# A change to a kernel

A Trainium2 kernel in raw Bass. Each change is traced through the code before it is run; then its result is given, and at the end why.

## The inputs

From the reference program:

~~~python
kernel_name = 'mk_conv_preact_d2_conv_nchw256_c097e9'
~~~

The reference program's inputs, by name, type and shape:

~~~text
x: float32 [4, 256, 64, 64]
L0_conv_cfc: float32 [256, 2]
L0_conv_theta_w: float32 [128, 256]
L0_conv_theta_b: float32 [128]
L0_conv_phi_w: float32 [128, 256]
L0_conv_phi_b: float32 [128]
L0_conv_g_w: float32 [128, 256]
L0_conv_g_b: float32 [128]
L0_conv_out_w: float32 [256, 128]
L0_conv_out_b: float32 [256]
L1_conv_w_qkv: float32 [768, 256]
L1_conv_w_out: float32 [256, 256]
L1_conv_b_out: float32 [256]
L1_conv_g: float32 [256]
~~~

## The kernel

This version passes the check below. Parts that the changes do not touch are left out, as marked.

~~~python
from contextlib import ExitStack
import concourse.bass as bass
from concourse import mybir
ALU = mybir.AluOpType
ACT = mybir.ActivationFunctionType
F32 = mybir.dt.float32
F32R = mybir.dt.float32r
AX = mybir.AxisListType
P = 128
N, C, L = 4, 256, 4096
KT = C // P
CH = C // 2
CK = 512
NCK = L // CK
QT = CK // P
NQ = 4
QW = L // NQ
JQ = QW // P
JT = L // P
GROUPS = 32
GC = C // GROUPS
PIECES = 4
EPS_GN = 1e-5
EPS_STD = 1e-5
EPS_LN = 1e-5
HEADS, DH = 8, 32
C_CFC0, C_CFC1, C_THB, C_PHB, C_GB, C_OUTB, C_BOUT, C_LNG = 0, 2, 4, 5, 6, 7, 9, 11
N_PAR = 13
def nonlocal_block(nc, x, par, wth, wph, wg, wout, x1):
    ctx = ExitStack()
    with ctx:
        def sb(name, shape, dt=F32):
            return ctx.enter_context(nc.sbuf_tensor(name, shape, dt))
        def sem(name):
            return ctx.enter_context(nc.semaphore(name))
        probs = sb("probs", [P, QT * NQ, QW])
        phi_h = sb("phi_h", [P, L], F32R)
        phi_l = sb("phi_l", [P, L], F32R)
# ... lines 39 to 67 left out
        ab = sb("ab", [P, 3, KT])
        mx = sb("mx", [P, QT, NQ])
        nm = sb("nm", [P, QT])
        den = sb("den", [P, 2, QT, NQ])
        dsum = sb("dsum", [P, 2, QT])
        def of_phi(buf, i):
            return buf[:, i * KT * CK:(i + 1) * KT * CK].rearrange("p (k c) -> p k c", k=KT)
        def of_gT(buf, i):
            tiles = KT * QT
            return buf[:, i * tiles:(i + 1) * tiles, :].rearrange("p (k t) q -> p k (t q)", k=KT)
        def of_pT(buf, i):
            return buf[:, KT * i:KT * (i + 1), :]
# ... lines 80 to 85 left out
        psA = ctx.enter_context(nc.psum_tensor("psA", [P, 2, 2 * CK], F32))
        psT = ctx.enter_context(nc.psum_tensor("psT", [P, 3, CK], F32))
        psO = ctx.enter_context(nc.psum_tensor("psO", [P, CK], F32))
# ... lines 89 to 130 left out
        A_BLOCK = QT * NQ + 2
        A_IMG = NCK + NCK * A_BLOCK + 2
        def a_idx(n, b, t, c):
            return n * A_IMG + NCK + b * A_BLOCK + t * NQ + c
        def a_tail(n, b):
            behind_scores = 0 if isinstance(b, int) and b == NCK - 1 else QT * NQ
            return n * A_IMG + NCK + (b + 1) * A_BLOCK + behind_scores
        def read(uses):
            return uses + 2
        T_STAGE = JT + 1
        T_IMG = NCK * T_STAGE
        T_INV = JT
        assert T_STAGE % 3 == 0
        def t_base(n, b):
            return n * T_IMG + b * T_STAGE
        def used(uses):
            return uses + 3
        def turned(c):
            return psO[:, :] if c % 2 == 0 else psT[:, 1, :]
        def out_tile(k, has_th):
            return psA[:, 1, k * CK:(k + 1) * CK] if has_th else psA[:, k, 0:CK]
        def cell(par, t, q):
            return probs[:, (t * NQ + q) if par == 0 else (q * NQ + t), :]
        x_v = x.rearrange("n (k p) l -> n p k l", p=P)
        x1_v = x1.rearrange("n (k p) l -> n p k l", p=P)
        block = ctx.enter_context(nc.Block())
        @block.sync
        def _(sp):
# ... lines 159 to 166 left out
            def stage(n, b, has_th):
                sp.wait_ge(res_free, 16 * (n * NCK + b + 1))
                sp.dma_start(res[:], x_v[n, :, :, bass.ds(b * CK, CK)]).then_inc(res_loaded, 16)
                if has_th:
                    sp.wait_ge(th_mm, n * NCK + b + 2)
                    sp.dma_start(sq[:], x_v[n, :, :, bass.ds((b + 2) * CK, CK)]).then_inc(sq_loaded, 16)
                sp.wait_ge(a_used, read(a_tail(n, b) + 2))
                sp.dma_start(x1_v[n, :, :, bass.ds(b * CK, CK)], res[:]).then_inc(res_free, 16)
            def load_x(n):
                for k in range(KT):
                    sp.dma_start(xs[:, k, :], x_v[n, :, k, :]).then_inc(x_loaded, 16)
            def image(n, last):
# ... lines 179 to 182 left out
                if last:
                    sp.sem_inc(x_loaded, 16 * KT)
                else:
                    load_x(n + 1)
                with sp.Fori(0, (NCK - 2) // 2) as pair:
# ... lines 188 to 212 left out
            def carry(i):
                pool.tensor_tensor(tick[:, i:i + 1], ab[:, 0, 0:1], ab[:, 0, 0:1], ALU.add)
            def s_block(n, b):
                pool.wait_ge(sq_loaded, 16 * (n * NCK + b + 1))
                carry(0)
                for k in range(KT):
                    ins = pool.tensor_scalar(sq[:, k, :], sq[:, k, :], ab[:, 0, k:k + 1], ab[:, 1, k:k + 1],
                                             ALU.mult, ALU.add)
                ins.then_inc(sq_ready, 1)
            def s_chunk(n, c):
                cols = slice(c * CK, (c + 1) * CK)
                for k in range(KT):
                    ins = pool.tensor_scalar(xs[:, k, cols], xs[:, k, cols], ab[:, 0, k:k + 1], ab[:, 1, k:k + 1],
                                             ALU.mult, ALU.add)
                ins.then_inc(s_ready, 1)
            def stage(n, b, has_th):
                pool.wait_ge(res_loaded, 16 * (n * NCK + b + 1))
                carry(2)
                for k in range(KT):
                    ins = pool.tensor_scalar(res[:, k, :], res[:, k, :], ab[:, 2, k:k + 1], ab[:, 1, k:k + 1],
                                             ALU.mult, ALU.add)
                ins.then_inc(res_ready, 1)
                if has_th:
                    s_block(n, b + 2)
            def first_chunks(n):
                pool.wait_ge(ab_ready, n + 1)
                carry(1)
                s_chunk(n, 0)
                s_chunk(n, 1)
            first_chunks(0)
            with pool.Fori(0, N) as n:
                for c in range(2, NCK):
                    s_chunk(n, c)
                    if c == 3:
                        s_block(n, 0)
                s_block(n, 1)
                with pool.Fori(0, (NCK - 2) // 2) as pair:
                    for e in range(2):
                        stage(n, pair * 2 + e, True)
                stage(n, NCK - 2, False)
                stage(n, NCK - 1, False)
                first_chunks(n + 1)
        @block.tensor
        def _(pe):
            pe.wait_ge(consts, 3)
            pe.wait_ge(w_loaded, 80)
            def three_pass(out, lh, ll, rh, rl, start, stop):
                pe.matmul(out, lh, rh, start=start, stop=False)
                pe.matmul(out, ll, rh, start=False, stop=False)
                return pe.matmul(out, lh, rl, start=False, stop=stop)
            def theta(n, b, out):
                pe.wait_ge(sq_ready, n * NCK + b + 1)
                for k in range(KT):
                    ins = pe.matmul(out, wth_s[:, k, :], sq[:, k, :], start=(k == 0), stop=(k == KT - 1))
                ins.then_inc(th_mm, 1)
            def scores(n, b, t, c):
                pe.wait_ge(a_used, read(a_idx(n, b, t, c) - 1))
                for h in range(2):
                    cols = slice(c * QW + h * CK, c * QW + (h + 1) * CK)
                    q = slice(t * P, (t + 1) * P)
                    ins = three_pass(psA[:, c % 2, h * CK:(h + 1) * CK], th_h[:, q], th_l[:, q],
                                     phi_h[:, cols], phi_l[:, cols], True, True)
                ins.then_inc(scored, 1)
            def turn(n, b, e, par, j):
                base = t_base(n, b)
                if j % JQ == 0:
                    pe.wait_ge(exped, (n * NCK + b + 1) * QT * NQ - NQ + j // JQ + 1)
                pe.wait_ge(t_used, used(base + j - 2))
                for t in range(QT):
                    ins = pe.transpose(psT[:, j % 3, t * P:(t + 1) * P],
                                       cell(par, t, j // JQ)[:, (j % JQ) * P:(j % JQ + 1) * P], ident[:])
                ins.then_inc(t_ready, 1)
            def weigh(n, b, j):
                pe.wait_ge(t_used, used(t_base(n, b) + j + 1))
                s = j % 4
                ins = three_pass(psO[:, :], gT_h[:, j, :], gT_l[:, j, :], pT_h[:, s, :], pT_l[:, s, :],
                                 j == 0, j == JT - 1)
                if j == JT - 1:
                    ins.then_inc(pv_done, 1)
            def group_means(n):
                pe.wait_ge(step, n * STEPS + 3)
                pe.matmul(psA[:, 0, 0:2 * KT], grp[:], me[:].rearrange("p a k -> p (a k)"),
                          start=True, stop=True).then_inc(gp_done, 1)
            def stage(n, b, e, par, has_a, has_th):
                base = t_base(n, b)
                for j in range(1, JQ):
                    turn(n, b, e, par, j)
                    if j >= 2:
                        weigh(n, b, j - 2)
                for t in range(QT - 1):
                    for c in range(NQ):
                        if has_a:
                            scores(n, b + 1, t, c)
                        elif (t, c) == (1, 0):
                            group_means(n + 1)
                        for j in range(JQ * (t + 1) + 2 * c, JQ * (t + 1) + 2 * c + 2):
                            turn(n, b, e, par, j)
                            weigh(n, b, j - 2)
                pe.wait_ge(dg_ready, n * NCK + b + 1)
                pe.wait_ge(t_used, used(base + T_INV - 2))
                pe.matmul(psT[:, T_INV % 3, :], ones[:], dg_h[:].rearrange("p t q -> p (t q)"),
                          start=True, stop=False)
                pe.matmul(psT[:, T_INV % 3, :], ones[:], dg_l[:].rearrange("p t q -> p (t q)"),
                          start=False, stop=True).then_inc(t_ready, 1)
                if has_a:
                    scores(n, b + 1, QT - 1, 0)
                weigh(n, b, JT - 2)
                if has_a:
                    scores(n, b + 1, QT - 1, 1)
                    scores(n, b + 1, QT - 1, 2)
                weigh(n, b, JT - 1)
                if has_a:
                    scores(n, b + 1, QT - 1, 3)
                tail = a_tail(n, b)
                if has_th:
                    pe.wait_ge(a_used, read(tail - 1))
                    theta(n, b + 2, psA[:, 0, 0:CK])
                pe.wait_ge(t_used, used(base + T_INV + 1))
                for k in range(KT):
                    if has_th:
                        if k == 0:
                            pe.wait_ge(a_used, read(tail))
                    else:
                        pe.wait_ge(a_used, read(tail - 1 + k))
                    pe.matmul(out_tile(k, has_th), wout_s[:, k * P:(k + 1) * P], o_n[:],
                              start=True, stop=True).then_inc(out_mm, 1)
                    if has_a and k == (0 if has_th else 1):
                        turn(n, b + 1, 1 - e, 1 - par, 0)
            group_means(0)
            pe.wait_ge(wh_ready, 1)
            pe.wait_ge(wl_ready, 1)
            with pe.Fori(0, N) as n:
                for c in range(NCK + 1):
                    if c == 3:
                        theta(n, 0, psT[:, 0, :])
                    if c < NCK:
                        pe.wait_ge(sh_ready, n * NCK + c + 1)
                        pe.wait_ge(sl_ready, n * NCK + c + 1)
                        pe.wait_ge(a_used, read(n * A_IMG + c - 1))
                        for w_h, w_l, half, done in ((wg_h, wg_l, 1, g_mm), (wph_h, wph_l, 0, phi_mm)):
                            for k in range(KT):
                                ins = three_pass(psA[:, c % 2, half * CK:(half + 1) * CK], w_h[:, k, :], w_l[:, k, :],
                                                 s_h[c][:, k, :], s_l[c][:, k, :], k == 0, k == KT - 1)
                            ins.then_inc(done, 1)
                    if c >= 1:
                        pe.wait_ge(g_copied, n * NCK + c)
                        if c >= 3:
                            pe.wait_ge(gTl_ready, n * NCK + c - 2)
                        for t in range(QT):
                            ins = pe.transpose(turned(c - 1)[:, t * P:(t + 1) * P],
                                               probs[:, (c - 1) % 2, t * P:(t + 1) * P], ident[:])
                        ins.then_inc(g_turned, 1)
                pe.wait_ge(thl_ready, n + 1)
                for t in range(QT):
                    for c in range(NQ):
                        scores(n, 0, t, c)
                pe.wait_ge(gTl_ready, (n + 1) * NCK)
                pe.wait_ge(a_used, read(a_idx(n, 0, QT, 0) - 1))
                theta(n, 1, psA[:, 0, 0:CK])
                turn(n, 0, 0, 0, 0)
                with pe.Fori(0, (NCK - 2) // 2) as pair:
                    for e in range(2):
                        stage(n, pair * 2 + e, 0, e, True, True)
                stage(n, NCK - 2, 0, 0, True, False)
                stage(n, NCK - 1, 1, 1, False, False)
        @block.scalar
        def _(act):
            def exp(n, b, par, t, c):
                if c == 0:
                    act.wait_ge(negmax, (n * NCK + b) * QT + t + 1)
                act.activation(cell(par, t, c), cell(par, t, c), ACT.Exp, bias=nm[:, t:t + 1],
                               accum_out=den[:, par, t, c:c + 1]).then_inc(exped, 1)
            def gate_root(n, i):
                src, dst, func, scale, at = ((3, 4, ACT.Sqrt, 1.0, R1), (7, 8, ACT.Sqrt, 1.0, R2),
                                             (9, 10, ACT.Exp, -1.0, R3))[i]
                act.wait_ge(step, n * STEPS + at)
                act.activation(sm[:, dst, :], sm[:, src, :], func, scale=scale).then_inc(root, 1)
            def s_high(n, c):
                act.wait_ge(s_ready, n * NCK + c + 1)
                act.activation(s_h[c], xs[:, :, c * CK:(c + 1) * CK], ACT.Copy).then_inc(sh_ready, 1)
            def theta_h(n, b, src):
                act.wait_ge(th_mm, n * NCK + b + 1)
                act.activation(th_h[:], src, ACT.Identity,
                               bias=pr[:, C_THB:C_THB + 1]).then_inc(thh_ready, 1)
            def prob_h(n, b, e, j):
                act.wait_ge(t_ready, t_base(n, b) + j + 1)
                act.activation(pT_h[:, j % 4, :], psT[:, j % 3, :], ACT.Copy).then_inc(pTh_ready, 1)
            def stage(n, b, e, par, has_a, has_th):
                for j in range(JQ):
                    prob_h(n, b, e, j)
                    if j % 2 == 0 and j > 0:
                        exp(n, b, par, QT - 1, j // 2)
                for t in range(QT - 1):
                    for c in range(NQ):
                        if has_a and t >= 1:
                            exp(n, b + 1, 1 - par, t - 1, c)
                        for j in range(JQ * (t + 1) + 2 * c, JQ * (t + 1) + 2 * c + 2):
                            prob_h(n, b, e, j)
                        if not has_a and t == 1 and c >= 1:
                            gate_root(n + 1, c - 1)
                        if not has_a and t == 2 and c >= 2:
                            s_high(n + 1, c - 2)
                act.wait_ge(t_ready, t_base(n, b) + T_INV + 1)
                act.activation(rb[:], psT[:, T_INV % 3, :], ACT.Copy).then_inc(rb_ready, 1)
                if has_a:
                    for c in range(NQ):
                        exp(n, b + 1, 1 - par, QT - 2, c)
                    exp(n, b + 1, 1 - par, QT - 1, 0)
# ... lines 421 to 431 left out
            with act.Fori(0, N) as n:
# ... lines 433 to 448 left out
                for t in range(QT - 1):
                    for c in range(NQ):
                        exp(n, 0, 0, t, c)
                exp(n, 0, 0, QT - 1, 0)
# ... lines 453 to 459 left out
        def _(dve):
            tt, ts_ = dve.tensor_tensor, dve.tensor_scalar
            mean, var = mv[:, :, 0], mv[:, :, 1]
            def channel_stats(c, k):
                return dve.bn_stats(bst[:, k, bass.ds(c, 1), :].rearrange("p a s -> p (a s)"),
                                    xs[:, k, bass.ds(c * CK, CK)])
            def chunk_stats(c):
                channel_stats(c, 0)
                channel_stats(c, 1).then_inc(stats, 1)
            def gate(n, part):
                first = (0, 3, R1, R2, R3)[part]
                count = [first]
                def link(ins):
                    count[0] += 1
                    ins.then_inc(step, 1)
                    dve.wait_ge(step, n * STEPS + count[0])
# ... lines 476 to 495 left out
                    link(tt(sm[:, 6, :], sm[:, 0, :], sm[:, 5, :], ALU.mult))
                    link(ts_(sm[:, 7, :], sm[:, 6, :], L / (L - 1.0), EPS_STD, ALU.mult, ALU.add))
                    assert count[0] == R2
                elif part == 3:
                    link(tt(sm[:, 0, :], mean, gs[:, 0, :], ALU.subtract))
                    link(tt(sm[:, 1, :], sm[:, 0, :], sm[:, 5, :], ALU.mult))
                    link(tt(sm[:, 2, :], sm[:, 1, :], pr[:, C_CFC0:C_CFC0 + KT], ALU.mult))
                    dve.wait_ge(root, 3 * n + 2)
                    link(tt(sm[:, 6, :], sm[:, 8, :], pr[:, C_CFC1:C_CFC1 + KT], ALU.mult))
                    link(tt(sm[:, 9, :], sm[:, 2, :], sm[:, 6, :], ALU.add))
                    assert count[0] == R3
                else:
                    dve.wait_ge(root, 3 * n + 3)
                    link(ts_(sm[:, 11, :], sm[:, 10, :], 1.0, None, ALU.add))
                    link(dve.reciprocal(sm[:, 0, :], sm[:, 11, :]))
                    link(tt(ab[:, 0, :], sm[:, 0, :], sm[:, 5, :], ALU.mult))
                    link(ts_(ab[:, 2, :], ab[:, 0, :], 1.0, None, ALU.add))
                    dve.scalar_tensor_tensor(out=ab[:, 1, :], in0=gs[:, 0, :], scalar=-1.0, in1=ab[:, 0, :],
                                             op0=ALU.mult, op1=ALU.mult).then_inc(ab_ready, 1)
                    assert count[0] == STEPS
            def s_low(n, c):
                dve.wait_ge(sh_ready, n * NCK + c + 1)
                tt(s_l[c], xs[:, :, c * CK:(c + 1) * CK], s_h[c].bitcast(F32),
                   ALU.subtract).then_inc(sl_ready, 1)
            def evac(n, b, par, t, c):
                dve.wait_ge(scored, (n * NCK + b) * QT * NQ + t * NQ + c + 1)
                dve.tensor_scalar(cell(par, t, c), psA[:, c % 2, :], 1.0, None, ALU.mult, ALU.max,
                                  accum_out=mx[:, t, c:c + 1]).then_inc(a_used, 1)
            def neg_max(n, b, t):
                dve.wait_ge(a_used, read(a_idx(n, b, t, NQ)))
                dve.tensor_reduce(nm[:, t:t + 1], mx[:, t, :], AX.X, ALU.max, negate=True).then_inc(negmax, 1)
            def low(out, ps, bias, high):
                if bias is None:
                    return dve.tensor_tensor(out, ps, high.bitcast(F32), ALU.subtract)
                return dve.scalar_tensor_tensor(out=out, in0=ps, scalar=bias, in1=high.bitcast(F32),
                                                op0=ALU.add, op1=ALU.subtract)
            def theta_l(n, b, src, done, count):
                dve.wait_ge(thh_ready, n * NCK + b + 1)
                low(th_l[:], src, pr[:, C_THB:C_THB + 1], th_h[:]).then_inc(done, count)
            def prob_l(n, b, e, j):
                dve.wait_ge(pTh_ready, (n * NCK + b) * JT + j + 1)
                low(pT_l[:, j % 4, :], psT[:, j % 3, :], None, pT_h[:, j % 4, :]).then_inc(t_used, 1)
            def inverse_sums(n, b, par):
                dve.wait_ge(exped, (n * NCK + b + 1) * QT * NQ)
                dve.tensor_reduce(dsum[:, 0, :], den[:, par, :, :], AX.X, ALU.add).then_inc(sums, 1)
                dve.wait_ge(sums, (n * NCK + b) * 3 + 1)
                dve.reciprocal(dsum[:, 1, :], dsum[:, 0, :]).then_inc(sums, 1)
                dve.wait_ge(sums, (n * NCK + b) * 3 + 2)
                for t in range(QT):
                    ins = dve.tensor_scalar(dg_h[:, t, :], ident[:], dsum[:, 1, t:t + 1], None, ALU.mult)
                ins.then_inc(sums, 1)
                dve.wait_ge(sums, (n * NCK + b) * 3 + 3)
                for t in range(QT):
                    ins = dve.scalar_tensor_tensor(out=dg_l[:, t, :], in0=ident[:], scalar=dsum[:, 1, t:t + 1],
                                                   in1=dg_h[:, t, :].bitcast(F32), op0=ALU.mult, op1=ALU.subtract)
                ins.then_inc(dg_ready, 1)
            def stage(n, b, e, par, has_a, has_th):
                for j in range(1, JQ):
                    prob_l(n, b, e, j)
                for t in range(QT - 1):
                    for c in range(NQ):
                        if has_a:
                            evac(n, b + 1, 1 - par, t, c)
                        for j in range(JQ * (t + 1) + 2 * c, JQ * (t + 1) + 2 * c + 2):
                            prob_l(n, b, e, j)
                        if t == 1 and c == 0:
                            inverse_sums(n, b, par)
                        if has_a and (t, c) == (1, 1):
                            dve.wait_ge(x_loaded, 16 * KT * (n + 1))
                            channel_stats(b, 0)
                        if has_a and (t, c) == (1, 3):
                            channel_stats(b, 1).then_inc(stats, 1)
                        if not has_a:
                            if (t, c) == (0, 2):
                                chunk_stats(b)
                                gate(n + 1, 0)
                            elif (t, c) == (1, 1):
                                gate(n + 1, 1)
                            elif (t, c) == (1, 2):
                                gate(n + 1, 2)
                            elif (t, c) == (1, 3):
                                gate(n + 1, 3)
                            elif (t, c) == (2, 0):
                                dve.wait_ge(res_ready, n * NCK + b + 1)
                                gate(n + 1, 4)
                            elif t == 2 and c >= 2:
                                s_low(n + 1, c - 2)
                    if has_a:
                        neg_max(n, b + 1, t)
                if has_a:
                    for c in range(NQ - 1):
                        evac(n, b + 1, 1 - par, QT - 1, c)
                dve.wait_ge(pv_done, n * NCK + b + 1)
                dve.wait_ge(rb_ready, n * NCK + b + 1)
                dve.tensor_tensor(o_n[:], psO[:], rb[:], ALU.mult).then_inc(t_used, 1)
                if has_a:
                    evac(n, b + 1, 1 - par, QT - 1, NQ - 1)
                    neg_max(n, b + 1, QT - 1)
                dve.wait_ge(res_ready, n * NCK + b + 1)
                for k in range(KT):
                    if has_th and k == 1:
                        theta_l(n, b + 2, psA[:, 0, 0:CK], a_used, 1)
                    if has_a and k == 1:
                        prob_l(n, b + 1, 1 - e, 0)
                    dve.wait_ge(out_mm, (n * NCK + b) * KT + k + 1)
                    ins = dve.scalar_tensor_tensor(out=res[:, k, :], in0=out_tile(k, has_th),
                                                   scalar=pr[:, C_OUTB + k:C_OUTB + k + 1], in1=res[:, k, :],
                                                   op0=ALU.add, op1=ALU.add)
                    if k == 1 or not has_th:
                        ins.then_inc(a_used, 1)
            dve.wait_ge(consts, 3)
            for c in range(NCK):
                if c % (NCK // PIECES) == 0:
                    dve.wait_ge(x_piece[c // (NCK // PIECES)], 16)
                chunk_stats(c)
            dve.wait_ge(w_loaded, 80)
            for part in range(5):
                gate(0, part)
            dve.wait_ge(wh_ready, 1)
            tt(wph_l[:], wph_s, wph_h[:].bitcast(F32), ALU.subtract)
            tt(wg_l[:], wg_s, wg_h[:].bitcast(F32), ALU.subtract).then_inc(wl_ready, 1)
            s_low(0, 0)
            s_low(0, 1)
            with dve.Fori(0, N) as n:
                for c in range(NCK + 1):
                    if c == 3:
                        theta_l(n, 0, psT[:, 0, :], thl_ready, 1)
                    if c + 2 < NCK:
                        s_low(n, c + 2)
                    if c < NCK:
                        dve.wait_ge(phih_ready, n * NCK + c + 1)
                        low(phi_l[:, c * CK:(c + 1) * CK], psA[:, c % 2, 0:CK], pr[:, C_PHB:C_PHB + 1],
                            phi_h[:, c * CK:(c + 1) * CK]).then_inc(a_used, 1)
                    if c >= 1:
                        dve.wait_ge(gTh_ready, n * NCK + c)
                        js = slice((c - 1) * QT, c * QT)
                        low(gT_l[:, js, :], turned(c - 1).rearrange("p (t q) -> p t q", t=QT), None,
                            gT_h[:, js, :]).then_inc(gTl_ready, 1)
                for t in range(QT):
                    for c in range(NQ):
                        evac(n, 0, 0, t, c)
                    neg_max(n, 0, t)
                theta_l(n, 1, psA[:, 0, 0:CK], a_used, 2)
                prob_l(n, 0, 0, 0)
                with dve.Fori(0, (NCK - 2) // 2) as pair:
                    for e in range(2):
                        stage(n, pair * 2 + e, 0, e, True, True)
                stage(n, NCK - 2, 0, 0, True, False)
                stage(n, NCK - 1, 1, 1, False, False)
R1, R2, R3, STEPS = 7, 11, 16, 20
def linear_attention_block(nc, x1, par, wqkv, wout, y):
    ctx = ExitStack()
    with ctx:
        def sb(name, shape, dt=F32):
            return ctx.enter_context(nc.sbuf_tensor("l1_" + name, shape, dt))
        def sem(name):
            return ctx.enter_context(nc.semaphore("l1_" + name))
        xb = sb("xb", [P, 2, KT, L])
        kraw = sb("kraw", [P, KT, L])
        vT = sb("vT", [P, JT, C])
        q = sb("q", [P, KT, L])
        tf = sb("tf", [P, KT, CK])
        t_h = sb("t_h", [P, 2, KT, CK], F32R)
        t_l = sb("t_l", [P, 2, KT, CK], F32R)
        wh = sb("wh", [P, KT, 3 * C], F32R)
        wl = sb("wl", [P, KT, 3 * C], F32R)
        wo = sb("wo", [P, KT, C])
        kT = sb("kT", [P, KT, CK])
        qs = sb("qs", [P, 2, 2, C])
        rq = sb("rq", [P, 2, 3, 2 * HEADS])
        kst = sb("kst", [P, KT, 2, NCK])
        kcol = sb("kcol", [P, 3, KT])
        cm = sb("cm", [P, KT, P])
        wsum = sb("wsum", [P, 2, KT])
        bsum = sb("bsum", [P, 1])
        bc = sb("bc", [P, KT])
        pr = sb("pr", [P, N_PAR])
        ident = sb("ident", [P, P])
        omean = sb("omean", [P, P])
        grp = sb("grp", [P, P])
        tick = sb("tick", [P, 4])
        bst = sb("bst", [P, KT, NCK, 6])
        mv = sb("mv", [P, KT, 2])
        me = sb("me", [P, 2, KT])
        gs = sb("gs", [P, 2, KT])
        sm = sb("sm", [P, 6, KT])
        ab = sb("ab", [P, 2, KT])
        epsc = sb("epsc", [P, 1])
# ... lines 684 to 693 left out
        ps = ctx.enter_context(nc.psum_tensor("l1_ps", [P, 8, CK], F32))
# ... lines 695 to 740 left out
        NP = NCK * 2
        NS = NCK * KT
        x1_v = x1.rearrange("n (k p) l -> n p k l", p=P)
        y_v = y.rearrange("n (k p) l -> n p k l", p=P)
        def chunk(c):
            return bass.ds(c * CK, CK)
# ... lines 747 to 785 left out
            def t_low(n, c, buf):
                pool.wait_ge(th_ready, n * NCK + c + 1)
                pool.tensor_tensor(t_l[:, buf, :, :], tf[:], t_h[:, buf, :, :].bitcast(F32),
                                   ALU.subtract).then_inc(tl_ready, 1)
            def q_norm(n, c, h):
                pool.wait_ge(q_inv, n * NP + c * 2 + h + 1)
                v = qs[:, h, :, :].rearrange("p t (a d) -> p (t a) d", d=DH)
                pool.tensor_tensor(v, v, rq[:, h, 2, :].unsqueeze(2).to_broadcast([P, 2 * HEADS, DH]),
                                   ALU.mult).then_inc(q_normed, 1)
            def chunk_qkv(n, c, buf, more):
                if more:
                    t_low(n, c + 1, 1 - buf)
                q_norm(n, c, 0)
                q_norm(n, c, 1)
# ... lines 800 to 816 left out
        def _(pe):
            def group_means(n):
                pe.wait_ge(step, n * G_STEPS + 3)
                pe.matmul(ps[:, 6, 0:2 * KT], grp[:], me[:].rearrange("p a k -> p (a k)"),
                          start=True, stop=True).then_inc(gp_done, 1)
# ... lines 822 to 830 left out
            def qv(n, c, buf, h, first):
                if first:
                    pe.wait_ge(yb_ready, n * NCK + 1 + h)
                else:
                    pe.wait_ge(v_copied, n * NP + c * 2 + h - 1)
                for t in range(2):
                    at = slice((2 * h + t) * P, (2 * h + t + 1) * P)
                    for k in range(KT):
                        for i, (a, b) in enumerate(((t_h, wh), (t_l, wh), (t_h, wl))):
                            ins = pe.matmul(ps[:, 2 * h + t, :], a[:, buf, k, at], b[:, k, 0:2 * C],
                                            start=(k == 0 and i == 0), stop=(k == KT - 1 and i == 2))
                ins.then_inc(qv_mm, 1)
            def k_proj(n, c, buf, o, first):
                if first:
                    pe.wait_ge(log_ready, n * NCK + 1 + o)
                else:
                    pe.wait_ge(k_copied, n * NS + c * KT + o - 1)
                w = slice((4 + o) * P, (5 + o) * P)
                for k in range(KT):
                    for i, (a, b) in enumerate(((wh, t_h), (wl, t_h), (wh, t_l))):
                        ins = pe.matmul(ps[:, 4 + o, :], a[:, k, w], b[:, buf, k, :],
                                        start=(k == 0 and i == 0), stop=(k == KT - 1 and i == 2))
                ins.then_inc(k_mm, 1)
            def q_turn(n, c, h, first):
                pe.wait_ge(q_normed, n * NP + c * 2 + h + 1)
                if not first:
                    pe.wait_ge(q_copied, n * NP + c * 2 + h - 1)
                for o in range(KT):
                    for t in range(2):
                        ins = pe.transpose(ps[:, 6 + h, (2 * o + t) * P:(2 * o + t + 1) * P],
                                           qs[:, h, t, o * P:(o + 1) * P], ident[:])
                ins.then_inc(q_turned, 1)
            def first_qv(n):
                pe.wait_ge(tl_ready, n * NCK + 1)
                pe.wait_ge(th_ready, n * NCK + 1)
                qv(n, 0, 0, 0, True)
            def chunk_qkv(n, c, buf, first, second=False):
                if not first:
                    pe.wait_ge(tl_ready, n * NCK + c + 1)
                    pe.wait_ge(th_ready, n * NCK + c + 1)
                    qv(n, c, buf, 0, first)
                k_proj(n, c, buf, 0, first)
                if not first:
                    q_turn(n, c - 1, 1, second)
                qv(n, c, buf, 1, first)
                k_proj(n, c, buf, 1, first)
                q_turn(n, c, 0, first)
            def k_turn(n, c, o, first):
                pe.wait_ge(k_exped, n * NS + c * KT + o + 1)
                if not first:
                    pe.wait_ge(kT_ready, n * NS + c * KT + o - 1)
                for t in range(QT):
                    ins = pe.transpose(ps[:, 4 + o, t * P:(t + 1) * P], ke[:, o, t * P:(t + 1) * P], ident[:])
                ins.then_inc(k_turned, 1)
            def context(n, c, o, start, stop):
                pe.wait_ge(kT_ready, n * NS + c * KT + o + 1)
                for t in range(QT):
                    ins = pe.matmul(ps[:, 6 + o, 0:P], kT[:, o, t * P:(t + 1) * P],
                                    vT[:, c * QT + t, o * P:(o + 1) * P],
                                    start=(start and t == 0), stop=(stop and t == QT - 1),
                                    skip_group_check=True)
                ins.then_inc(ctx_mm, 1)
            def y_prod(n, c, par, first):
                if not first:
                    pe.wait_ge(yb_ready, n * NCK + c + 1)
                for o in range(KT):
                    for g in range(KT):
                        ins = pe.matmul(ps[:, 2 * par + o, :], mT[:, g, o * P:(o + 1) * P], q[:, g, chunk(c)],
                                        start=(g == 0), stop=(g == KT - 1))
                ins.then_inc(y_mm, 1)
            def var(n, c, par):
                pe.wait_ge(ss_ready, n * NCK + c + 1)
                pe.matmul(ps[:, 4 + par, :], omean[:], ssq[:, par, :], start=True, stop=True).then_inc(var_mm, 1)
# ... lines 904 to 946 left out
        def _(act):
# ... lines 948 to 953 left out
            def t_high(n, c, buf):
                act.wait_ge(t_normed, n * NCK + c + 1)
                act.activation(t_h[:, buf, :, :], tf[:], ACT.Copy).then_inc(th_ready, 1)
            def q_exp(n, c, h):
                act.wait_ge(q_shifted, n * NP + c * 2 + h + 1)
                act.activation(qs[:, h, :, :], qs[:, h, :, :], ACT.Exp).then_inc(q_exped, 1)
            def v_copy(n, c, h):
                act.activation(vT[:, bass.ds(c * QT + 2 * h, 2), :], ps[:, 2 * h:2 * h + 2, C:2 * C],
                               ACT.Copy).then_inc(v_copied, 1)
            def q_copy(n, c, h):
                act.wait_ge(q_turned, n * NP + c * 2 + h + 1)
                act.activation(q[:, :, bass.ds(c * CK + h * 2 * P, 2 * P)],
                               ps[:, 6 + h, :].rearrange("p (o t) -> p o t", o=KT), ACT.Copy).then_inc(q_copied, 1)
            def chunk_qkv(n, c, buf, first, more):
                if more and not first:
                    t_high(n, c + 1, 1 - buf)
                q_exp(n, c, 0)
                v_copy(n, c, 0)
                if not first:
                    q_copy(n, c - 1, 1)
                if not more:
                    k_exp(n, 0, 0, True)
                q_exp(n, c, 1)
                if not more:
                    k_exp(n, 0, 1, True)
                v_copy(n, c, 1)
                q_copy(n, c, 0)
            def k_exp(n, c, o, first):
                if first:
                    act.wait_ge(k_negmax, n * KT + o + 1)
                else:
                    act.wait_ge(k_turned, n * NS + c * KT + o - 1)
                act.activation(ke[:, o, :], kraw[:, o, chunk(c)], ACT.Exp, bias=kcol[:, 0, o:o + 1],
                               accum_out=kst[:, o, 1, bass.ds(c, 1)]).then_inc(k_exped, 1)
            def square(n, c, par):
                act.wait_ge(y_mm, n * NCK + c + 1)
                for o in range(KT):
                    ins = act.activation(sqr[:, par, o, :], ps[:, 2 * par + o, :], ACT.Square, bias=bc[:, o:o + 1])
                ins.then_inc(sq_ready, 1)
            def y_copy(n, c, par, first):
                if not first:
                    act.wait_ge(y_ready, n * NCK + c - 1)
                for o in range(KT):
                    ins = act.activation(yb[:, par, o, :], ps[:, 2 * par + o, :], ACT.Identity, bias=bc[:, o:o + 1])
                ins.then_inc(yb_ready, 1)
            def inverse_deviation(n, c, par):
                act.wait_ge(var_mm, n * NCK + c + 1)
                act.activation(logv[:, par, :], ps[:, 4 + par, :], ACT.Ln, bias=epsc[:, 0:1]).then_inc(log_ready, 1)
                act.wait_ge(log_ready, n * NCK + c + 3)
                act.activation(rstd[:, par, :], logv[:, par, :], ACT.Exp, scale=-0.5).then_inc(rstd_ready, 1)
            def next_image(n):
                act.wait_ge(step, n * G_STEPS + G_ROOT)
                act.activation(sm[:, 4, :], sm[:, 3, :], ACT.Sqrt).then_inc(root, 1)
                act.preload_act_table_set("natural_log_exp_and_others")
                t_high(n, 0, 0)
# ... lines 1009 to 1038 left out
        def _(dve):
            def heads(ap):
                return ap.rearrange("p t (a d) -> p t a d", d=DH)
            def t_norm(n, c, half, first=False):
                if not first:
                    dve.wait_ge(tl_ready, n * NCK + c)
                for k in range(KT):
                    ins = dve.tensor_scalar(tf[:, k, :], xb[:, half, k, chunk(c)], ab[:, 0, k:k + 1],
                                            ab[:, 1, k:k + 1], ALU.mult, ALU.add)
                ins.then_inc(t_normed, 1)
            def q_shift(n, c, h):
                i = n * NP + c * 2 + h
                dve.wait_ge(qv_mm, i + 1)
                src = heads(ps[:, 2 * h:2 * h + 2, 0:C])
                dve.tensor_reduce(rq[:, h, 0, :], src, AX.X, ALU.max).then_inc(q_maxed, 1)
                dve.wait_ge(q_maxed, i + 1)
                dve.tensor_tensor(heads(qs[:, h, :, :]), src,
                                  rq[:, h, 0, :].rearrange("p (t a) -> p t a", t=2).unsqueeze(3)
                                  .to_broadcast([P, 2, HEADS, DH]), ALU.subtract).then_inc(q_shifted, 1)
            def q_sum(n, c, h):
                i = n * NP + c * 2 + h
                dve.wait_ge(q_exped, i + 1)
                dve.tensor_reduce(rq[:, h, 1, :], heads(qs[:, h, :, :]), AX.X, ALU.add).then_inc(q_summed, 1)
                dve.wait_ge(q_summed, i + 1)
                dve.reciprocal(rq[:, h, 2, :], rq[:, h, 1, :]).then_inc(q_inv, 1)
            def k_copy(n, c, o):
                dve.wait_ge(k_mm, n * NS + c * KT + o + 1)
                dve.tensor_scalar(kraw[:, o, chunk(c)], ps[:, 4 + o, :], 1.0, None, ALU.mult, ALU.max,
                                  accum_out=kst[:, o, 0, bass.ds(c, 1)]).then_inc(k_copied, 1)
            def k_max(n, o):
                dve.wait_ge(k_copied, (n + 1) * NS - 1 + o)
                dve.tensor_reduce(kcol[:, 0, o:o + 1], kst[:, o, 0, :], AX.X, ALU.max,
                                  negate=True).then_inc(k_negmax, 1)
            def kT_copy(n, c, o, first):
                if not first:
                    dve.wait_ge(ctx_mm, n * NS + c * KT + o - 1)
                dve.wait_ge(k_turned, n * NS + c * KT + o + 1)
                dve.tensor_copy(kT[:, o, :], ps[:, 4 + o, :]).then_inc(kT_ready, 1)
            def z_and_y(n, c, par, half):
                dve.wait_ge(rstd_ready, n * NCK + c + 1)
                for o in range(KT):
                    ins = tt(yb[:, par, o, :], yb[:, par, o, :], rstd[:, par, :], ALU.mult)
                ins.then_inc(z_ready, 1)
                dve.wait_ge(z_ready, n * NCK + c + 1)
                for o in range(KT):
                    at = xb[:, half, o, chunk(c)]
                    ins = dve.scalar_tensor_tensor(out=at, in0=yb[:, par, o, :], scalar=pr[:, C_LNG + o:C_LNG + o + 1],
                                                   in1=at, op0=ALU.mult, op1=ALU.add)
                ins.then_inc(y_ready, 1)
            tt = dve.tensor_tensor
            mean, var = mv[:, :, 0], mv[:, :, 1]
            class Steps:
                def __init__(self, sem, first, done=0):
                    self.sem, self.first, self.done = sem, first, done
                def __call__(self, ins):
                    self.done += 1
                    ins.then_inc(self.sem, 1)
                    dve.wait_ge(self.sem, self.first + self.done)
            def channel_means(n):
                link = Steps(step, n * G_STEPS)
                dve.wait_ge(stats, (n + 1) * NCK)
                dve.memset(tick[:, 0:1], 0.0)
                for k in range(KT):
                    ins = dve.bn_aggr(mv[:, k, :], bst[:, k, :, :])
                link(ins)
                dve.tensor_copy(me[:, 0, :], mean)
                link(tt(sm[:, 0, :], mean, mean, ALU.mult))
                link(tt(me[:, 1, :], sm[:, 0, :], var, ALU.add))
            def norm_columns(n):
                link = Steps(step, n * G_STEPS, 3)
                dve.wait_ge(gp_done, n + 1)
                link(dve.tensor_copy(gs[:].rearrange("p a k -> p (a k)"), ps[:, 6, 0:2 * KT]))
                link(tt(sm[:, 1, :], gs[:, 0, :], gs[:, 0, :], ALU.mult))
                link(tt(sm[:, 2, :], gs[:, 1, :], sm[:, 1, :], ALU.subtract))
                link(dve.tensor_scalar(sm[:, 3, :], sm[:, 2, :], EPS_GN, None, ALU.add))
                assert link.done == G_ROOT
                dve.wait_ge(root, n + 1)
                link(dve.reciprocal(ab[:, 0, :], sm[:, 4, :]))
                link(dve.scalar_tensor_tensor(out=ab[:, 1, :], in0=gs[:, 0, :], scalar=-1.0, in1=ab[:, 0, :],
                                              op0=ALU.mult, op1=ALU.mult))
                assert link.done == G_STEPS
            def chunk_stats(c, buf):
                for k in range(KT):
                    ins = dve.bn_stats(bst[:, k, bass.ds(c, 1), :].rearrange("p a s -> p (a s)"),
                                       xb[:, buf, k, chunk(c)])
                ins.then_inc(stats, 1)
            for c in range(NCK):
                if c % (NCK // PIECES) == 0:
                    dve.wait_ge(x_piece[c // (NCK // PIECES)], 16)
                chunk_stats(c, 0)
            channel_means(0)
            norm_columns(0)
            t_norm(0, 0, 0, True)
            dve.wait_ge(w_loaded, 48)
            dve.wait_ge(consts, 5)
            dve.wait_ge(b_mean, 1)
            dve.tensor_copy(bsum[:], ps[:, 0, 0:1]).then_inc(bc_ready, 1)
            dve.wait_ge(bc_ready, 1)
            dve.tensor_scalar(bc[:], pr[:, C_BOUT:C_BOUT + KT], bsum[:], None,
                              ALU.subtract).then_inc(bc_ready, 1)
            for k in range(KT):
                dve.wait_ge(wh_ready, k + 1)
                for dst, src in ((0, 0), (C, 2 * C), (2 * C, C)):
                    ins = dve.tensor_tensor(wl[:, k, dst:dst + C], wf[:, k, src:src + C],
                                            wh[:, k, dst:dst + C].bitcast(F32), ALU.subtract)
                ins.then_inc(wl_ready, 1)
            dve.tensor_reduce(wsum[:, 0, :], wo[:], AX.X, ALU.add).then_inc(wo_step, 1)
            dve.wait_ge(wo_step, 1)
            dve.tensor_scalar(wsum[:, 1, :], wsum[:, 0, :], -1.0 / C, None, ALU.mult).then_inc(wo_step, 1)
            dve.wait_ge(wo_step, 2)
            for k in range(KT):
                ins = dve.tensor_scalar(wo[:, k, :], wo[:, k, :], wsum[:, 1, k:k + 1], None, ALU.add)
            ins.then_inc(wo_step, 1)
            t_norm(0, 1, 0)
            q_shift(0, 0, 0)
            with dve.Fori(0, N // 2) as two:
              for half in range(2):
                n = two * 2 + half
                def chunk_qk(c, first=False, last=False):
                    for h in range(2):
                        if not (first and h == 0):
                            q_shift(n, c, h)
                        k_copy(n, c, h)
                        if last:
                            k_max(n, h)
                        q_sum(n, c, h)
                chunk_qk(0, first=True)
                with dve.Fori(1, NCK - 1) as c:
                    t_norm(n, c + 1, half)
                    chunk_qk(c)
                chunk_qk(NCK - 1, last=True)
                dve.wait_ge(x_loaded[1 - half], two * 16 * KT + 16 * KT)
                for o in range(KT):
                    kT_copy(n, 0, o, True)
                chunk_stats(0, 1 - half)
                with dve.Fori(1, NCK) as c:
                    for o in range(KT):
                        kT_copy(n, c, o, False)
                    chunk_stats(c, 1 - half)
                mlink = Steps(m_step, n * M_STEPS)
                dve.wait_ge(k_exped, (n + 1) * NS)
                mlink(dve.tensor_reduce(kcol[:, 1, :], kst[:, :, 1, :], AX.X, ALU.add))
                mlink(dve.reciprocal(kcol[:, 2, :], kcol[:, 1, :]))
                dve.wait_ge(ctx_mm, (n + 1) * NS)
                for g in range(KT):
                    for a in range(P // DH):
                        r = slice(a * DH, (a + 1) * DH)
                        ins = dve.tensor_scalar(cm[r, g, r], ps[r, 6 + g, r], DH ** -0.5 / L, None, ALU.mult)
                mlink(ins)
                dve.wait_ge(m_mm, 2 * n + 1)
                mlink(dve.tensor_copy(kraw[:, 0, 4 * C:5 * C], ps[:, 0, 0:KT * P]))
                channel_means(n + 1)
                dve.wait_ge(m_mm, 2 * n + 2)
                for g in range(KT):
                    ins = dve.tensor_scalar(mT[:, g, :], ps[:, 1, g * C:(g + 1) * C], kcol[:, 2, g:g + 1], None,
                                            ALU.mult)
                ins.then_inc(m_step, 1)
                norm_columns(n + 1)
                t_norm(n + 1, 0, 1 - half, True)
                with dve.Fori(0, NCK // 2 - 1) as pair:
                    for e in range(2):
                        z_and_y(n, pair * 2 + e, e, half)
                t_norm(n + 1, 1, 1 - half)
                z_and_y(n, NCK - 2, 0, half)
                q_shift(n + 1, 0, 0)
                z_and_y(n, NCK - 1, 1, half)
G_ROOT, G_STEPS, M_STEPS = 7, 9, 5
def program(nc, x, par, wth, wph, wg, wout, wqkv, wo, y):
    x1 = nc.dram_tensor("x1_between", [N, C, L], F32, kind="Internal").ap()
    nonlocal_block(nc, x, par, wth, wph, wg, wout, x1)
    linear_attention_block(nc, x1, par, wqkv, wo, y)
def kernel(**inputs):
    import numpy as np
    import concourse.bacc as bacc
    from concourse.bass_utils import run_bass_kernel_spmd
    def columns(a):
        return np.asarray(a).reshape(-1, P).T
    i = {name: np.asarray(a) for name, a in inputs.items()}
    par = np.concatenate([columns(a) for a in (
        i["L0_conv_cfc"][:, 0], i["L0_conv_cfc"][:, 1], i["L0_conv_theta_b"], i["L0_conv_phi_b"], i["L0_conv_g_b"],
        i["L0_conv_out_b"], i["L1_conv_b_out"], i["L1_conv_g"])], axis=1)
    arrays = {"x": i["x"].reshape(N, C, L), "par": par, "wth": i["L0_conv_theta_w"].T, "wph": i["L0_conv_phi_w"].T,
              "wg": i["L0_conv_g_w"].T, "wout": i["L0_conv_out_w"].T, "wqkv": i["L1_conv_w_qkv"].T,
              "wo": i["L1_conv_w_out"].T}
    nc = bacc.Bacc("TRN2", target_bir_lowering=False, num_devices=1)
    fed, args = {}, []
    for name, a in arrays.items():
        fed[f"in_{name}"] = np.ascontiguousarray(a)
        args.append(nc.dram_tensor(f"in_{name}", a.shape, mybir.dt.from_np(a.dtype), kind="ExternalInput").ap())
    args.append(nc.dram_tensor("out_y", [N, C, L], F32, kind="ExternalOutput").ap())
    program(nc, *args)
    r = run_bass_kernel_spmd(nc, [fed], core_ids=[0])
    return r.results[0]["out_y"].reshape(N, C, 64, 64)
~~~

## The check

Each version is built for the chip and then run in the instruction-level simulator with its race detector on. The run must end, and the outputs must be finite and agree with the reference within bounds. A version can fail by a data race, a semaphore race, a deadlock, NaN or inf, wrong values, a read of memory that it has not written, or a refusal by the build. The simulator fills memory that was never written with NaN and refuses most reads of bytes that still belong to an earlier tile. The race detector takes semaphore waits and drains, with what follows from them, as order. Queue order serves between TensorE's matmuls and transposes, except in the row-tile case below; on another engine it does not order a compute instruction's write after an earlier compute instruction's read, whatever the distance. It also counts as data races, when nothing orders them, two engines on one PSUM bank and 32-partition quadrant, reads included; two matmuls from different row tiles of one tiling mode into one bank and quadrant; and two Pool instructions in which different Q7 cores both read or both write the same 16 partitions, the cores being counted from each operand's start partition. A wait on an engine's compute instruction covers its earlier compute instructions. Most reads of SBUF or PSUM bytes last written under another tensor's name are refused, padding included.

## Change 1, to the kernel above

~~~diff
--- before.py
+++ after.py
@@ -316,13 +316,12 @@
                           start=False, stop=True).then_inc(t_ready, 1)
                 if has_a:
                     scores(n, b + 1, QT - 1, 0)
+                    scores(n, b + 1, QT - 1, 1)
                 weigh(n, b, JT - 2)
                 if has_a:
-                    scores(n, b + 1, QT - 1, 1)
                     scores(n, b + 1, QT - 1, 2)
+                    scores(n, b + 1, QT - 1, 3)
                 weigh(n, b, JT - 1)
-                if has_a:
-                    scores(n, b + 1, QT - 1, 3)
                 tail = a_tail(n, b)
                 if has_th:
                     pe.wait_ge(a_used, read(tail - 1))
@@ -583,14 +582,12 @@
                     if has_a:
                         neg_max(n, b + 1, t)
                 if has_a:
-                    for c in range(NQ - 1):
+                    for c in range(NQ):
                         evac(n, b + 1, 1 - par, QT - 1, c)
+                    neg_max(n, b + 1, QT - 1)
                 dve.wait_ge(pv_done, n * NCK + b + 1)
                 dve.wait_ge(rb_ready, n * NCK + b + 1)
                 dve.tensor_tensor(o_n[:], psO[:], rb[:], ALU.mult).then_inc(t_used, 1)
-                if has_a:
-                    evac(n, b + 1, 1 - par, QT - 1, NQ - 1)
-                    neg_max(n, b + 1, QT - 1)
                 dve.wait_ge(res_ready, n * NCK + b + 1)
                 for k in range(KT):
                     if has_th and k == 1:
@@ -1156,12 +1153,15 @@
                 n = two * 2 + half
                 def chunk_qk(c, first=False, last=False):
                     for h in range(2):
-                        if not (first and h == 0):
+                        if first and h == 0:
+                            q_sum(n, c, 0)
+                        else:
                             q_shift(n, c, h)
                         k_copy(n, c, h)
                         if last:
                             k_max(n, h)
-                        q_sum(n, c, h)
+                        if not (first and h == 0):
+                            q_sum(n, c, h)
                 chunk_qk(0, first=True)
                 with dve.Fori(1, NCK - 1) as c:
                     t_norm(n, c + 1, half)
~~~

### Trace

1. The hunks, in order.
 - PE `stage`: the last-row scores move. New order: scores 0, scores 1, `weigh(JT-2)`, scores 2, scores 3, `weigh(JT-1)`. This touches `psA[:, c % 2]`, `scored` and waits on `a_used`.
 - DVE `stage`: all four evacs of row QT-1 and `neg_max(n, b+1, QT-1)` now precede the waits on `pv_done` and `rb_ready` and the `o_n` multiply. This touches `a_used`, `negmax`, `mx`, `nm`, `t_used`.
 - DVE `chunk_qk` (second block): for first and h == 0, `q_sum(n, 0, 0)` precedes `k_copy(n, 0, 0)`. This touches `q_exped`, `q_summed`, `q_inv`, `k_copied`.

2. PE hunk, slot reuse. `scores(n, b, t, c)` waits for `a_used >= read(a_idx - 1)`, that is a_idx + 1. The uses before index a_idx-1 plus that one are counted, so cell c needs the evac of cell c-2, which used the same half `c % 2`. Scores 1 needs the evac of (2,3); scores 2 the evac of (3,0); scores 3 the evac of (3,1). The order of psA users is unchanged: 0, 1, 2, 3, then theta or out. The counts therefore still name the same evacs.

3. Does PE block before `weigh(JT-1)` on a DVE step that needs that weigh? Scores 3 needs evac (3,1). DVE reaches evac (3,0) after prob_l of j = 31 and neg_max(2), and needs no pv_done. JT = 32 and JQ = 8: the t loop to t = 2 ends with j = 8*3+2*3+1 = 31. `weigh(JT-2)` waits `t_used >= used(base+31)`, which is base+34. With three initial uses this counts prob_l up to j = 30 inclusive. Those prob_l instructions precede the evacs on DVE. `weigh(JT-1)` asks one more, j = 31. No cycle.

4. DVE now runs evac (3,3) before `o_n`. It needs scores 3, which needs evac (3,1), already issued. Then `neg_max(3)` waits `a_used >= read(a_idx(n,b+1,3,4))`, which must count through evac (3,3). a_idx(…,3,4) is 16 past the block start, so read gives start+18; the two increments behind the previous scores must be checked. A_BLOCK = 18, and the a_idx of block b+1 starts at NCK+(b+1)*18. a_used before block b+1's scores, for b = 0: NCK from phi, 16 evacs, 2 from theta_l(n,1), giving NCK+18, which equals that start. After 16 evacs it is start+16; `read` adds 2, so 2 initial increments lie in left-out lines, as t_used's 3 must. Consistent, and no out-tile increment of stage b is needed: those come after, in `a_tail`.

5. Does the earlier neg_max write `nm[:, 3]` while ACT still reads it? ACT's `exp(n, b, par, 3, j//2)` for the current block run at j = 2, 4, 6 of its first JQ. `inverse_sums` on DVE waits for `exped` of all 16 of block b before this, at (1,0). So those reads are over. `mx` is read by neg_max(3) after its own evac, under the wait. Closed.

6. Evac (3,3) writes `cell(1-par, 3, 3)`. In `probs`, index for par 0 is t*4+q, for the other q*4+t; (3,3) is 15 in both. The old block's cell with index 15 under par is also (3,3), transposed by turns j = 24..31 on PE. Is evac (3,3) ordered after turn j = 31? `prob_l` of 31 waits `pTh_ready`, which ACT raises after `t_ready` of turn 31, and DVE runs it earlier. Cells 3, 7, 11 follow likewise.

7. `o_n` and `t_used`. `pv_done` comes from `weigh(JT-1)`. `rb` needs `t_ready` T_INV, from the `ones` matmuls, which wait `t_used` for j = 30 and `dg_ready`. ACT's rb copy precedes its `exp(…, QT-2, c)` group, which needs neg_max(2), already issued. `exp(3, 0)` needs negmax(3), now earlier. No dependence on o_n appears there.
 Theta on PE waits `read(tail-1)`: tail = start of b+2's out portion, n*A_IMG+NCK+(b+1)*18+16, so the wait counts evac (3,2); slot 0 is free. The out matmul at k = 0 waits `read(tail)` for evac (3,3), slot 1. Both still met.

8. `q_sum(n, 0, 0)` earlier. It waits `q_exped >= n*NP+1`. ACT's `chunk_qkv(n, 0, …, first)` begins with `q_exp(0,0)`, waiting `q_shifted`, given by `q_shift(n,0,0)` issued before the loop. It needs no k_copy. The ACT lines before chunk 0 are left out; `t_high` for chunk 1 may sit there, waiting `t_normed` from `t_norm(n, 1, …)`, which DVE issued earlier. PE `k_proj(n,0,…,0)` waits only `log_ready` when first.

9. Do q_sum's counts and readers shift? `q_summed` is i+1 with i = n*NP, same order among q_sums, since h = 1 follows. `rq[:,0,1]` and `rq[:,0,2]` are separate slots from the max. Pool's `q_norm` waits `q_inv` and multiplies `qs` in place after q_sum's read. `k_copy` order is unchanged and `k_max` uses only last. The call `chunk_qk(c)` in the Fori has first False: unchanged.

10. Forecast: a pass. The riskiest access is evac (3,3) over probs cell 15, closed by `dve.wait_ge(pTh_ready, …)` in prob_l for j = 31; the remaining uncertainty lies in left-out ACT lines.

Verdict before the run: it passes the check (chance of passing: 90 in 100).

### Result

The version passed the check.

## Why change 1 passed

A near version deadlocked:

~~~text
DeadlockException: Deadlock detected!
simulate(): machine quiescent with 7 timeline(s) still parked — deadlock:
  The program has branches, so an instruction said to be still to come may never run.
  Core 0: DVE is stuck at I-7088 (TensorReduce, kernel.py:1061): l1_q_exped (Sem171) is 64 and must be >= 65. Everything found on this core that adds to it has run; ACT I-6130 (Activation, kernel.py:959) is the last in program order.
  Core 0: ACT is stuck at I-7107 (EventSemaphore): barrier_Pool_Activation_PE_DVE_SP_release (Sem97) is 0 and must be >= 1. PL I-7116 (EventSemaphore) would add 4, but comes 1 instruction after I-7115, where PL is stuck.
[cut]
~~~

From that version to this one:

~~~diff
--- before.py
+++ after.py
@@ -317,11 +317,10 @@
                 if has_a:
                     scores(n, b + 1, QT - 1, 0)
+                    scores(n, b + 1, QT - 1, 1)
                 weigh(n, b, JT - 2)
                 if has_a:
-                    scores(n, b + 1, QT - 1, 1)
                     scores(n, b + 1, QT - 1, 2)
+                    scores(n, b + 1, QT - 1, 3)
                 weigh(n, b, JT - 1)
-                if has_a:
-                    scores(n, b + 1, QT - 1, 3)
                 tail = a_tail(n, b)
                 if has_th:
@@ -584,12 +583,10 @@
                         neg_max(n, b + 1, t)
                 if has_a:
-                    for c in range(NQ - 1):
+                    for c in range(NQ):
                         evac(n, b + 1, 1 - par, QT - 1, c)
+                    neg_max(n, b + 1, QT - 1)
                 dve.wait_ge(pv_done, n * NCK + b + 1)
                 dve.wait_ge(rb_ready, n * NCK + b + 1)
                 dve.tensor_tensor(o_n[:], psO[:], rb[:], ALU.mult).then_inc(t_used, 1)
-                if has_a:
-                    evac(n, b + 1, 1 - par, QT - 1, NQ - 1)
-                    neg_max(n, b + 1, QT - 1)
                 dve.wait_ge(res_ready, n * NCK + b + 1)
                 for k in range(KT):
@@ -1152,5 +1149,4 @@
             t_norm(0, 1, 0)
             q_shift(0, 0, 0)
-            q_sum(0, 0, 0)
             with dve.Fori(0, N // 2) as two:
               for half in range(2):
@@ -1158,5 +1154,7 @@
                 def chunk_qk(c, first=False, last=False):
                     for h in range(2):
-                        if not (first and h == 0):
+                        if first and h == 0:
+                            q_sum(n, c, 0)
+                        else:
                             q_shift(n, c, h)
                         k_copy(n, c, h)
@@ -1204,5 +1202,4 @@
                 z_and_y(n, NCK - 2, 0, half)
                 q_shift(n + 1, 0, 0)
-                q_sum(n + 1, 0, 0)
                 z_and_y(n, NCK - 1, 1, half)
 G_ROOT, G_STEPS, M_STEPS = 7, 9, 5
~~~

The easiest place to break is `q_sum`, which waits with `dve.wait_ge(q_exped, i + 1)`, where i = n*NP + c*2 + h and NP = 16.

In the passing version the early sum is `q_sum(n, c, 0)` under `if first and h == 0:` in `chunk_qk`. It runs only for images n = 0 to 3, so its largest wait is 49. ACT's `chunk_qkv` for that image, chunk 0, skips `t_high` when `first` and goes straight to `q_exp(n, c, 0)`. That needs `q_shift(n, 0, 0)`, issued earlier on DVE, and not the `k_copy` that now follows the sum.

The near version instead had `q_sum(n + 1, 0, 0)` after the tail `q_shift(n + 1, 0, 0)`. For n = 3 this asks for 4*16 + 1 = 65. Four images give 4*16 = 64 increments, and ACT never exponentiates a fifth image. The message shows exactly this: DVE at I-7088 sees `l1_q_exped` 64 against 65, every found increment has run, and ACT is already at a release barrier.

Removing the two sums outside `chunk_qk` and placing one inside it gives each first half one sum, within a real image. The deciding rule, that every wait needs enough increments, rests on code and message.

On a chip. No chip run of this version is shown, and a pass in the simulator leaves that open.

The trace in hindsight. The forecast was right. Step 8 decided it: the moved sum needs only `q_exp`, fed by an earlier `q_shift`. It did not compare the last image's count, 49, with the 64 increments.

Four statements are false. Step 2's "plus that one" counts one use too many: a_idx + 1 less the two initial increments leaves only the uses before index a_idx-1, the last of them the evac of cell c-2, as that step then rightly concludes. Step 7's `ones` matmuls "wait `t_used` for j = 30": `used(base + T_INV - 2)` is base + 33, which counts prob_l through j = 29. Step 7's "start of b+2's out portion": `tail` indexes stage b's tail, theta for b+2 and then out for b. Step 8's "issued before the loop" holds for n = 0 only; for n = 1 to 3 the previous image's end issues that `q_shift`.

The initial two and three increments in steps 4 and 3, and the ACT order in step 8, rested partly on left-out lines; the pass settles those doubts in the simulator.

To carry over. When a waiting step is moved across a loop boundary in a kernel that prefetches the next image, compute its wait for the image after the last and check that the producer still runs for it. Harmless tail work such as `q_shift(n + 1, 0, 0)` does not make its successor safe.
